# A change to a kernel

A Trainium2 kernel in raw Bass. Each change is traced through the code before it is run; then its result is given, and at the end why.

## The inputs

From the reference program:

~~~python
kernel_name = 'mk_decoder_preln_d4_seqx_r8_71f38a'
~~~

The reference program's inputs, by name, type and shape:

~~~text
x: float32 [32, 64, 128]
ctx_1024: float32 [32, 64, 128]
fside_BxS2_0: float32 [32, 64]
mask_BxS2_ff1: float32 [32, 64]
L0_attn_W: float32 [128, 384]
L0_attn_b: float32 [384]
L0_xattn_ig_kernel: float32 [384, 4]
L0_xattn_ig_bias: float32 [4]
L0_xattn_fg_kernel: float32 [384, 4]
L0_xattn_fg_bias: float32 [4]
L0_xattn_outnorm_weight: float32 [4, 32]
L0_ffn_clip_x: float32 [1]
L0_ffn_clip_down: float32 [1]
L0_ffn_w_gate: float32 [352, 128]
L0_ffn_w_up: float32 [352, 128]
L0_ffn_w_down: float32 [128, 352]
L1_attn_Wq: float32 [128, 128]
L1_attn_bq: float32 [128]
L1_attn_Wk: float32 [128, 128]
L1_attn_bk: float32 [128]
L1_attn_Wv: float32 [128, 128]
L1_attn_bv: float32 [128]
L1_attn_Wo: float32 [128, 128]
L1_attn_bo: float32 [128]
L1_attn_gamma: float32 [16]
L1_xattn_Wq: float32 [128, 128]
L1_xattn_Wk: float32 [128, 32]
L1_xattn_Wv: float32 [128, 32]
L1_xattn_Wo: float32 [128, 128]
L1_xattn_time_bias_weight: float32 []
L1_ffn_ln1_w: float32 [128]
L1_ffn_ln1_b: float32 [128]
L1_ffn_ln2_w: float32 [128]
L1_ffn_ln2_b: float32 [128]
L1_ffn_conv_w: float32 [128, 1, 3]
L1_ffn_attn_w: float32 [128, 384]
L1_ffn_proj_w: float32 [128, 128]
L1_ffn_router_w: float32 [128, 4]
L1_ffn_expert_wv: float32 [4, 128, 1024]
L1_ffn_expert_proj: float32 [4, 512, 128]
L2_attn_W_qkv: float32 [128, 384]
L2_xattn_W: float32 [128, 256]
L2_xattn_b: float32 [128]
L2_ffn_centroids: float32 [8, 128]
L2_ffn_W1: float32 [8, 128, 512]
L2_ffn_b1: float32 [8, 512]
L2_ffn_W2: float32 [8, 512, 128]
L2_ffn_b2: float32 [8, 128]
L3_attn_W_in: float32 [3072, 128]
L3_attn_b_in: float32 [3072]
L3_attn_W_out: float32 [128, 1024]
L3_attn_b_out: float32 [128]
L3_xattn_W_v: float32 [128, 128]
L3_xattn_b_v: float32 [128]
L3_xattn_W_k: float32 [128, 128]
L3_xattn_b_k: float32 [128]
L3_xattn_W_q: float32 [128, 128]
L3_xattn_b_q: float32 [128]
L3_xattn_W_o: float32 [128, 128]
L3_xattn_b_o: float32 [128]
L3_ffn_gate_w: float32 [64, 128]
L3_ffn_gate_b: float32 [64]
L3_ffn_expert_w: float32 [64, 128, 128]
L3_ffn_expert_b: float32 [64, 128]
~~~

## The kernel

This version passes the check below. Parts that the changes do not touch are left out, as marked.

~~~python
from contextlib import ExitStack
import numpy as np
import concourse.bass as bass
from concourse import mybir
from concourse.alu_op_type import AluOpType as ALU
ACT = mybir.ActivationFunctionType
F32 = mybir.dt.float32
BF16 = mybir.dt.bfloat16
I32 = mybir.dt.int32
AX = mybir.AxisListType.X
RMAX = bass.bass_isa.ReduceOp.max
NSEQ, SEQ, D = 32, 64, 128
P = 128
TILES = NSEQ * SEQ // P
TPG = 4
GROUPS = TILES // TPG
BPG = 2 * TPG
TOK = TPG * P
# ... lines 19 to 21 left out
E2, DFF2 = 8, 512
E3 = 64
# ... lines 24 to 41 left out
STEP0 = {"l1x": 0, "l1f": 8, "l3a": 16, "l3x": 24}
D_STEPS, D_SHIFTS = 32, 24
# ... lines 44 to 50 stand in the diff
        out[name] = (at, n)
        at += n
# ... lines 53 to 55 left out
        self.sem, self.per, self.made = sem, per, 0
    def at(self, g, k):
        return g * self.per + (k + 1)
class Own:
    def __init__(self, eng, sig, g):
        self.eng, self.sig, self.g, self.last = eng, sig, g, None
    def did(self, ins, sig=None):
        sig = sig or self.sig
        ins.then_inc(sig.sem, 1)
        self.last = (sig, sig.made)
        sig.made += 1
        return ins
    def sync(self):
        sig, k = self.last
        self.eng.wait_ge(sig.sem, sig.at(self.g, k))
class Banks:
# ... lines 72 to 75 left out
    def claim(self, pe, g, key, reader):
        u = len(self.claims)
        if u >= BANKS:
            before = self.claims[u - BANKS]
            self.wait_read(pe, g, before)
        self.claims.append(key)
        self.slot[key] = u % BANKS
        self.reader[key] = reader
        return self.psum[:, u % BANKS, :]
    def fill(self, key, ins):
        reader = self.reader[key]
        self.read_no[key] = (reader, self.counts[reader])
        self.counts[reader] += 1
        self.fill_no[key] = self.filled.made
        self.filled.made += 1
        ins.then_inc(self.filled.sem, 1)
    def wait_read(self, eng, g, key):
        reader, k = self.read_no[key]
        eng.wait_ge(self.read[reader].sem, self.read[reader].at(g, k))
    def take(self, eng, g, key):
        eng.wait_ge(self.filled.sem, self.filled.at(g, self.fill_no[key]))
        return self.psum[:, self.slot[key], :]
    def done(self, own, key, ins):
        reader, k = self.read_no[key]
        sig = self.read[reader]
        assert sig.made == k, (key, sig.made, k)
        own.did(ins, sig)
def build(nc, io, out, stop=99):
# ... lines 104 to 107 left out
    with ExitStack() as ctx:
# ... lines 109 to 111 left out
        def sig(name, per):
            if name not in sems:
                sems[name] = Signal(ctx.enter_context(nc.semaphore(name)), per)
            assert sems[name].per == per, name
            return sems[name]
# ... lines 117 to 120 left out
        C = {n: consts[:, o:o + k] for n, (o, k) in OC.items()}
# ... lines 122 to 124 left out
        x_all = sb("x_all", [P, TILES, D])
        xg = sb("xg", [P, TPG, D])
        y_g = sb("y_g", [P, TPG, D])
# ... lines 128 to 130 left out
        xnT = sb("xnT", [P, TOK])
        ctxT = sb("ctxT", [P, TOK])
# ... lines 133 to 150 left out
        t_a = sb("t_a", [P, 3, TOK])
# ... lines 152 to 170 left out
        b2sb = sb("b2sb", [E2, D])
        b3sb = sb("b3sb", [E3, D])
# ... lines 173 to 178 left out
        small = sb("small", [P, 8, 64])
# ... lines 180 to 183 left out
        bm3 = sb("bm3", [P, 4])
# ... lines 185 to 187 left out
        g4b, g4c, onehot, pick_f = (a.rearrange("p (j e) -> p j e", j=TPG) for a in
                                    (qT[:, 0:256], qT[:, 256:512], oT[:, 0:256], oT[:, 256:512]))
        picked = pick_f.bitcast(I32)
        gT = kT[0:E3, :]
        mlw = sb("mlw", [P, 10, 16])
        bigD = t_b[:, 0:2, :].rearrange("p a t -> p (a t)").rearrange("p (j n) -> p j n", j=TPG)
        oraw = region_c[:, 2048:2048 + TPG * 132].rearrange("p (j h d) -> p j h d", j=TPG, h=4)
# ... lines 195 to 197 left out
        def banks(phase, uses, act, dve):
            return Banks(sig(phase + "_psum_filled", uses), sig(phase + "_psum_read_by_act", act),
# ... lines 200 to 206 stand in the diff
        def wait_load(eng, name, g=0, n=1):
            eng.wait_ge(loaded(name, n).sem, loaded(name, n).at(g, 16 * n - 1))
        def settle(eng):
            eng.nop(nofuse=True)
# ... lines 211 to 216 left out
        def _(pe):
            ident = C["ident"]
            def mm(o, l, r, start=True, stop=True):
                return nc.tensor.matmul(o, l, r, start=start, stop=stop)
            def tr(o, i):
                n = i.shape[0]
                return nc.tensor.transpose(o, i, ident[0:n, 0:n])
            def tile(ap, j):
                return ap[:, P * j:P * j + P]
# ... lines 226 to 238 left out
            def full(B, g, key, w, rhs, reader):
                b = B.claim(pe, g, key, reader)
                B.fill(key, mm(b[:, :], w, rhs))
            def token_rows(B, g, key, lhs, rhs, n, reader="dve"):
                b = B.claim(pe, g, key, reader)
                for j in range(TPG):
                    ins = mm(b[:, n * j:n * j + n], tile(lhs, j), rhs)
                B.fill(key, ins)
# ... lines 247 to 268 left out
            def single_head(B, g, t, wqkv, n_ln, xn_sig, shift_exp):
# ... lines 270 to 284 left out
                for j in range(TPG):
                    ins = mm(b[:, P * j:P * j + P], probsT[:, 0, P * j:P * j + P], v_tm[:, j, :])
# ... lines 287 to 296 stand in the diff
                        for e in range(2):
# ... lines 298 to 310 stand in the diff
                def w_rows(j):
                    b = A_.claim(pe, g, ("l0x", "w", j), "dve")
                    A_.fill(("l0x", "w", j), mm(b[:, 0:256], C["blockones"], bigD[:, j, :]))
# ... lines 314 to 320 left out
                def outer(j):
# ... lines 322 to 324 left out
                    A_.wait_read(pe, g, ("l0x", "cT", j))
                    for p in range(2):
                        for e in range(2):
                            ins = mm(b[64 * e:64 * e + 64, 66 * p:66 * p + 66],
# ... lines 329 to 336 stand in the diff
                    if j == 0:
                        pe.wait_ge(sig("b_xq", 1).sem, sig("b_xq", 1).at(g, 0))
                    return t_a[:, 1, P * j:P * j + P]
                turn(B_, g, "xiT", src)
                B_.wait_read(pe, g, "xiT")
# ... lines 342 to 353 left out
            def values(g, t, src, w):
                b = D_.claim(pe, g, (t, "v"), "dve")
                for s in range(BPG):
                    for e in range(2):
                        ins = mm(b[64 * e:64 * e + 64, 64 * s:64 * s + 64], seq(src, s), w[:, 64 * e:64 * e + 64])
                D_.fill((t, "v"), ins)
            def mix(g, t, s, pT):
# ... lines 361 to 370 left out
                if i == 3:
                    D_.fill(key, ins)
            def project_out(g, t, w):
                D_.wait_read(pe, g, (t, "o", 1))
# ... lines 375 to 382 stand in the diff
                    r = slice(32 * i, 32 * i + 32)
                    for tt in range(2):
                        for e in range(2):
                            q = 2 * (2 * J + tt) + e
                            ins = mm(b[64 * e:64 * e + 64, 256 * tt:256 * tt + 256], seq(qT, q)[r, :],
                                     mT[r, :, SEQ * q:SEQ * q + SEQ])
                    D_.fill((t, "s", s), ins)
                def probs_turn(s):
                    b = D_.claim(pe, g, (t, "pT", s), "act")
                    pe.wait_ge(sig("d_exp", D_STEPS).sem, sig("d_exp", D_STEPS).at(g, STEP0[t] + s))
                    for p in range(4):
                        ins = tr(b[:, P * p:P * p + P], soft[:, s % 4, P * p:P * p + P])
                    D_.fill((t, "pT", s), ins)
                for i in range(12):
                    if i < 8:
                        scores(i)
                    if 2 <= i < 10:
                        probs_turn(i - 2)
                    if i >= 4:
                        s = i - 4
                        D_.wait_read(pe, g, (t, "pT", s))
                        if s == 0:
                            D_.wait_read(pe, g, (t, "v"))
                        mix(g, t, s, lambda tt, p, e: probsT[:, s % 4, 256 * tt + P * p + 64 * e:256 * tt + P * p + 64 * e + 64])
            with nc.tensor.Fori(0, GROUPS) as g:
# ... lines 408 to 416 left out
                for n in range(10):
# ... lines 418 to 426 left out
                    if n >= 2:
                        s = n - 2
                        D_.wait_read(pe, g, (t, "s", s))
# ... lines 430 to 442 stand in the diff
                CONV = sig("d_conv", 1)
# ... lines 444 to 451 left out
                for i, name in enumerate("qk"):
                    def src(j):
                        if i == 0:
# ... lines 455 to 461 stand in the diff
                D_.wait_read(pe, g, (t, "xnT"))
                token_rows(D_, g, (t, "router"), xnT, C["router"], E1)
# ... lines 464 to 494 left out
                for e in range(E2 + 1):
                    if e < E2:
                        for c in range(4):
                            full(D_, g, (t, "up", e, c), w2a_e[:, e, P * c:P * c + P], xnT[:, :], "act")
# ... lines 499 to 514 stand in the diff
                    t = ("l3a", hh)
# ... lines 516 to 529 left out
                    pe.wait_ge(QK.sem, QK.at(g, 8 * hh + 7))
# ... lines 531 to 543 left out
                    def probs_turn(j):
                        b = D_.claim(pe, g, (t, "pT", j), "act")
                        pe.wait_ge(sig("d_exp", D_STEPS).sem, sig("d_exp", D_STEPS).at(g, STEP0["l3a"] + 4 * hh + 2 * (j // 2) + 1))
# ... lines 547 to 569 left out
                    for j in range(TPG):
                        for c in range(4):
                            ins = mm(b[:, P * j:P * j + P], oT3[:, c, P * j:P * j + P],
# ... lines 573 to 584 stand in the diff
                D_.wait_read(pe, g, (t, "xnT"))
                token_rows(D_, g, (t, "gate"), xnT, C["gate3"], E3)
                wait_load(pe, "exp3", g)
# ... lines 588 to 605 stand in the diff
                if got != want:
                    print("BANKS", got, want)
        @block.scalar
        def _(act):
            def run(own, o, i, f=ACT.Copy, sig_=None, **k):
                own.did(nc.scalar.activation(o, i, f, **k), sig_)
            def evac(B, own, g, key, o, width=512, view=None, rows=slice(0, P), f=ACT.Identity, **k):
                b = B.take(act, g, key)[rows, 0:width]
                B.done(own, key, nc.scalar.activation(o, view(b) if view else b, f, **k))
            def masked(B, own, g, key, bias):
                b = B.take(act, g, key)
                for r in range(4):
                    ins = nc.scalar.activation(mT[:, r, :], b[:, :], ACT.Identity, scale=C["headmask"][:, r:r + 1],
                                               **({"bias": bias[:, r:r + 1]} if bias is not None else {}))
                    if r < 3:
                        own.did(ins)
                B.done(own, key, ins)
# ... lines 623 to 633 left out
            T = sig("setup_tdiff", 2)
            for i in range(2):
                act.wait_ge(T.sem, T.at(0, i))
                run(own, tbias[:, 8 * i:8 * i + 8, :], tbias[:, 8 * i:8 * i + 8, :], ACT.Ln,
                    sig("setup_tlog", 2), bias=1.0)
            with nc.scalar.Fori(0, GROUPS) as g:
                own = Own(act, sig("a_act", 1), g)
# ... lines 641 to 653 stand in the diff
                    run(own, soft[:, j, 0:256], soft[:, j, 0:256], ACT.Exp, DEX)
                def turned(j):
                    evac(A_, own, g, (t, "cT", j), probsT[:, j, 0:256], 256)
# ... lines 657 to 663 left out
            with nc.scalar.Fori(0, GROUPS) as g:
                own = Own(act, sig("b_act", 0), g)
                evac(B_, own, g, "xiT", xiT[:, :], bias=C_negmagic)
                for c in range(NCH0):
                    if c == 0:
                        act.wait_ge(sig("b_scales", 1).sem, 1)
                    evac(B_, own, g, ("gate", c), soft[0:FF0C, c, :], rows=slice(0, FF0C), f=ACT.Silu,
                         scale=wsc[0:FF0C, 8 + c:9 + c])
# ... lines 672 to 675 left out
            def softmax_heads(own, g, t):
                SH, EX = sig("d_shift", D_SHIFTS), sig("d_exp", D_STEPS)
                def exps(s):
                    if t == "l3x":
                        D_.wait_read(act, g, (t, "s", s))
                        run(own, soft[:, s % 4, :], soft[:, s % 4, :], ACT.Exp, EX, scale=SC8)
                    else:
                        act.wait_ge(SH.sem, SH.at(g, STEP0[t] + s))
                        run(own, soft[:, s % 4, :], soft[:, s % 4, :], ACT.Exp, EX)
                def turned(s):
                    evac(D_, own, g, (t, "pT", s), probsT[:, s % 4, :])
                for i in range(10):
                    if i < 8:
                        exps(i)
                    if i >= 2:
                        turned(i - 2)
            with nc.scalar.Fori(0, GROUPS) as g:
                own = Own(act, sig("d_act", D_OWN["act"]), g)
                t = "l1a"
                evac(D_, own, g, (t, "xnT"), xnT[:, :])
                masked(D_, own, g, (t, "q"), bm1)
# ... lines 697 to 705 stand in the diff
                evac(D_, own, g, (t, "xnT"), hpad[:, :, 2:SEQ + 2], view=lambda b: b.rearrange("p (s t) -> p s t", s=BPG),
                     scale=C["ln1w"], bias=C["ln1b"])
                evac(D_, own, g, (t, "q"), qT[:, :], scale=SC8)
# ... lines 709 to 723 left out
                for e in range(E2):
                    if e >= 2:
                        D_.take(act, g, (t, "down", e - 2))
# ... lines 727 to 733 stand in the diff
                    SH, EX = sig("d_shift", D_SHIFTS), sig("d_exp", D_STEPS)
                    def exps(j):
                        act.wait_ge(SH.sem, SH.at(g, STEP0["l3a"] + 4 * hh + j))
# ... lines 737 to 740 left out
                    def o_turned(j):
                        evac(D_, own, g, (t, "oT", j), oT3[:, :, P * j:P * j + P],
                             view=lambda b: b.rearrange("p (c t) -> p c t", c=4))
# ... lines 744 to 752 stand in the diff
                evac(D_, own, g, (t, "xnT"), xnT[:, :])
                evac(D_, own, g, (t, "oneT"), gT[:, :], rows=slice(0, E3))
        @block.vector
        def _(dve):
# ... lines 757 to 783 left out
            def heads(ap, h):
                return ap.rearrange("p (h d) -> p h d", h=h)
            def single_head(B, own, g, t, bv, dst, shift, exp):
# ... lines 787 to 807 left out
                for j in range(TPG):
                    ins = V.scalar_tensor_tensor(dst[:, j, :], b[:, P * j:P * j + P], small[:, 2, j:j + 1], dst[:, j, :],
                                                 ALU.mult, ALU.add)
                    if j < TPG - 1:
# ... lines 812 to 821 stand in the diff
            own.sync()
# ... lines 823 to 844 left out
            for i, w in enumerate((wg_nat, wu_nat)):
                sc = wsc[0:FF0C, 4 * i:4 * i + 4]
# ... lines 847 to 857 left out
            sc = wsc[:, 16:17]
# ... lines 859 to 882 left out
            with V.Fori(0, GROUPS) as g:
                own = Own(dve, sig("a_dve", D_OWN["a"]), g)
                XN = sig("a_xn", 12)
                own.did(V.tensor_copy(xg[:, :, :], x_all[:, bass.ds(g * TPG, TPG), :]))
                own.sync()
                norm(own, g, xg, xn, "a", 0, XN)
# ... lines 889 to 898 stand in the diff
                own.did(V.scalar_tensor_tensor(ml(0), gates[:, :, 4:8], -1.0, gates[:, :, 4:8], ALU.mult, ALU.max), sig("a_absf", 1))
                dve.wait_ge(sig("a_softplus", 1).sem, sig("a_softplus", 1).at(g, 0))
                own.did(V.scalar_tensor_tensor(ml(3), gates[:, :, 4:8], 0.0, ml(2), ALU.min, ALU.subtract), sig("a_logf", 1))
# ... lines 902 to 922 left out
                own.did(V.tensor_tensor(mlw[:, 8, :], mlw[:, 4, :], mlw[:, 6, :], ALU.add), sig("a_maxlog", 1))
# ... lines 924 to 961 stand in the diff
                settle(dve)
                own.did(V.tensor_copy(x_all[:, bass.ds(g * TPG, TPG), :], xg[:, :, :]))
                norm(own, g, xg, xn, "a", 3, XN)
# ... lines 965 to 979 left out
            with V.Fori(0, GROUPS) as g:
# ... lines 981 to 984 left out
                for c in range(NCH0):
                    b = B_.take(dve, g, ("up", c))
                    B_.wait_read(dve, g, ("gate", c))
# ... lines 988 to 1016 left out
            def values(own, g, t, bias):
                b = D_.take(dve, g, (t, "v"))
                for e in range(2):
                    r = slice(64 * e, 64 * e + 64)
                    o = vbd[r, :, :, e, 0:8]
                    i = b[r, :].rearrange("p (s q d) -> p s q d", s=BPG, q=8)
                    if bias is None:
                        ins = V.tensor_copy(o, i)
                    else:
                        ins = V.tensor_tensor(o, i, bc(bias[r, :].rearrange("p (q d) -> p q d", q=8).unsqueeze(1), [64, BPG, 8, 8]), ALU.add)
                    if e == 0:
                        own.did(ins)
                D_.done(own, (t, "v"), ins)
            def head_out(own, g, t, J):
                b = D_.take(dve, g, (t, "o", J))
                o = b[:, 0:288].rearrange("p (h d) -> p h d", h=32)
                dst = heads(o_tm[:, 2 * J:2 * J + 2, :].rearrange("p t d -> p (t d)"), 32)
                f = rs[:, J, :]
                if t == "l1a":
                    if J == 0:
                        dve.wait_ge(sig("decay_ready", 1).sem, 1)
                        own.did(V.tensor_copy(rs[:, :, :].rearrange("p a (t h) -> p (a t) h", t=2), bc(decay[:, :].unsqueeze(1), [P, 4, 16])))
                        own.sync()
                else:
# ... lines 1041 to 1053 stand in the diff
                m_all = bc(m.unsqueeze(3), [P, 2, 4, SEQ])
                if mask is None:
                    own.did(V.tensor_reduce(m, b, AX, ALU.max))
# ... lines 1057 to 1065 left out
            def softmax_heads(own, g, t):
                for i in range(8):
                    if t == "l1x":
                        mask = bc(tbias[:, bass.ds(g * TPG + 2 * (i // 4), 2), :].unsqueeze(2), [P, 2, 4, SEQ])
                    else:
                        mask = causal2 if t == "l1f" else None
                    soft_step(own, g, (t, "s", i), i % 4, soft[:, i % 4, :].rearrange("p (t h k) -> p t h k", t=2, h=4), mask)
                head_out(own, g, t, 0)
                head_out(own, g, t, 1)
            with V.Fori(0, GROUPS) as g:
                own = Own(dve, sig("d_dve", D_OWN["dve"]), g)
                XN = sig("d_xn", 4 * 10)
                own.did(V.tensor_copy(xg[:, :, :], x_all[:, bass.ds(g * TPG, TPG), :]))
                own.sync()
# ... lines 1080 to 1085 stand in the diff
                                                              bc(C["tri01"].unsqueeze(1), [P, 8, SEQ]), ALU.mult))
# ... lines 1087 to 1098 stand in the diff
                norm(own, g, y_g, xn, "d", 3, XN)
                D_.wait_read(dve, g, (t, "xnT"))
# ... lines 1101 to 1107 left out
                for i in range(2):
                    b = D_.take(dve, g, (t, "qk", i))
                    src = heads(b, 64)
                    dst = heads(t_b[:, i, :], 64)
                    tmp = heads(t_a[:, i, :], 64)
                    own.did(V.tensor_tensor(dst, src, bc(C["cos8"].unsqueeze(1), [P, 64, 8]), ALU.mult))
                    own.did(V.tensor_tensor(tmp[:, :, 0:4], src[:, :, 4:8], bc(C["sin8"][:, 0:4].unsqueeze(1), [P, 64, 4]), ALU.mult))
                    D_.done(own, (t, "qk", i), V.tensor_tensor(tmp[:, :, 4:8], src[:, :, 0:4], bc(C["sin8"][:, 4:8].unsqueeze(1), [P, 64, 4]), ALU.mult))
                    own.sync()
# ... lines 1117 to 1123 stand in the diff
                lg = g4[:, :, 0:E1]
                D_.done(own, (t, "router"), V.tensor_copy(lg, heads(b[:, 0:TPG * E1], TPG)))
# ... lines 1126 to 1149 left out
                wait_load(dve, "ctxT_d", g)
                own.did(V.tensor_reduce(small[:, 5, 0:BPG], heads(ctxT[:, :], BPG), AX, ALU.add))
                own.sync()
                own.did(V.tensor_scalar(heads(t_a[:, 0, :], BPG), bc(small[:, 5, 0:BPG].unsqueeze(2), [P, BPG, SEQ]), 1.0 / SEQ,
                                        None, ALU.mult), sig("d_ctxmean", 1))
# ... lines 1155 to 1161 stand in the diff
                D_.done(own, (t, "cent"), V.tensor_scalar(g4[:, :, 0:E2], heads(b[:, 0:TPG * E2], TPG), -1.0, 88.0, ALU.mult, ALU.min))
                own.sync()
                own.did(V.memset(small[:, 6, 0:1], 0.0), sig("d_cent", 1))
# ... lines 1165 to 1184 left out
                own.did(V.reciprocal(small[:, 3, 0:TPG], small[:, 2, 0:TPG]))
                own.sync()
                own.did(V.tensor_tensor(one2, one2, bc(small[:, 3, 0:TPG].unsqueeze(2), [P, TPG, E2]), ALU.mult), sig("d_gates2", 1))
# ... lines 1188 to 1196 stand in the diff
                    for k, names in enumerate((("b3q", "b3qs"), ("b3k", "b3ks"))):
                        for c in range(4):
                            n = 8 * hh + 4 * k + c
# ... lines 1200 to 1208 left out
                    for i in range(4):
                        b = D_.take(dve, g, (t, "v", i))
                        for e in range(2):
                            r = slice(64 * e, 64 * e + 64)
                            bias = C["b3v"][r, 256 * hh:256 * hh + 256].rearrange("p (q d) -> p q d", q=4)
# ... lines 1214 to 1221 left out
                    for j in range(TPG):
                        EX = sig("d_exp", D_STEPS)
                        dve.wait_ge(EX.sem, EX.at(g, STEP0["l3a"] + 4 * hh + 2 * (j // 2) + 1))
                        own.did(V.tensor_reduce(rs[:, j % 2, 0:8], heads(soft[:, j, :], 8), AX, ALU.add))
                        own.sync()
                        own.did(V.reciprocal(rs[:, j % 2, 8:16], rs[:, j % 2, 0:8]))
                        b = D_.take(dve, g, (t, "o", j))
# ... lines 1229 to 1240 stand in the diff
                D_.done(own, (t, "gate"), V.tensor_tensor(g4[:, :, :], heads(b[:, 0:TPG * E3], TPG),
                                                          bc(C["gate3b"].unsqueeze(1), [P, TPG, E3]), ALU.add))
# ... lines 1243 to 1245 left out
                own.did(V.tensor_copy(picked[:, :, :], onehot[:, :, :]), sig("d_pick", 1))
                own.sync()
                dve.wait_ge(sig("d_acc_zero", 1).sem, sig("d_acc_zero", 1).at(g, 0))
                for c in range(E3 // 4):
                    for j in range(TPG):
                        b = D_.take(dve, g, (t, "e", c, j))
                        if c:
                            D_.wait_read(dve, g, (t, "e", c - 1, j))
# ... lines 1254 to 1268 stand in the diff
            G = nc.gpsimd
            def root(own, g, ph, n):
                VS = sig(ph + "_var", N_NORMS[ph])
# ... lines 1272 to 1303 left out
            with G.Fori(0, GROUPS) as g:
# ... lines 1305 to 1314 left out
                for hh in range(2):
                    if hh:
                        D_.take(pool, g, (("l3a", 0), "s", TPG - 1))
                    for k in range(2):
                        for c in range(4):
                            n = 8 * hh + 4 * k + c
                            D_.wait_read(pool, g, (("l3a", hh), "p", k, c, 1))
# ... lines 1322 to 1328 left out
        def _(sp):
            def dma(o, i, name, n=1):
                sp.dma_start(o, i).then_inc(loaded(name, n).sem, 16)
# ... lines 1332 to 1350 left out
            sp.wait_ge(sig("vbd0_blank", 1).sem, 1)
            load_vbd0(0)
            dma(wd[:, :], io["wd"], "wd")
# ... lines 1354 to 1360 stand in the diff
            wait_load(sp, "ctxT_a", GROUPS)
            load_ctxT("ctxT_d", 0)
            B_.take(sp, GROUPS - 1, ("up", NCH0 - 1))
# ... lines 1364 to 1366 left out
            with sp.Fori(0, GROUPS) as g:
                D_.take(sp, g, ("l1m", "down", E1 - 1))
                dma(region_a[:, :], io["e3"], "exp3")
                D_.take(sp, g, (("l3a", 1), "o", TPG - 1))
                load_exp2()
                D_.take(sp, g, ("l3x", "v"))
# ... lines 1373 to 1379 stand in the diff
            wait_load(sp, "exp2", GROUPS, 2)
            wait_load(sp, "exp1", GROUPS, 2)
            wait_load(sp, "b2b3", 0, 2)
            wait_load(sp, "out", GROUPS - 1)
# ... lines 1384 to 1412 left out
def kernel(**inputs):
# ... lines 1414 to 1426 left out
        return np.repeat(w.reshape(D, 4, 1, 8), 4, axis=2).reshape(D, D)
# ... lines 1428 to 1464 left out
    ctxT = np.concatenate([flat.T, flat[0:TOK].T], axis=1)
# ... lines 1466 to 1489 left out
~~~

## The check

Each version is built for the chip and then run in the instruction-level simulator with its race detector on. The run must end, and the outputs must be finite and agree with the reference within bounds. A version can fail by a data race, a semaphore race, a deadlock, NaN or inf, wrong values, a read of memory that it has not written, or a refusal by the build. The simulator fills memory that was never written with NaN and refuses most reads of bytes that still belong to an earlier tile.

## Change 1, to the kernel above

~~~diff
--- before.py
+++ after.py
@@ -44,7 +44,7 @@
 SC64 = 64.0 ** -0.5
 N_NORMS = {"a": 4, "d": 11}
 D_BANKS = (324, 115, 209)
-D_OWN = {"a": 50, "act": 12, "dve": 235, "pool": 12}
+D_OWN = {"a": 52, "act": 12, "dve": 234, "pool": 12}
 def offsets(parts):
     at, out = 0, {}
     for name, n in parts:
@@ -200,7 +200,7 @@
                          sig(phase + "_psum_read_by_dve", dve), psum)
         def bc(ap, shape):
             return ap.to_broadcast(shape)
-        S_, A_, B_, C_, D_ = (banks("setup", 9, 0, 9), banks("a", 26, 17, 9), banks("b", 9, 5, 4),
+        S_, A_, B_, C_, D_ = (banks("setup", 9, 0, 9), banks("a", 27, 17, 10), banks("b", 9, 5, 4),
                               banks("c", 1, 0, 1), banks("d", *D_BANKS))
         def loaded(name, n=1):
             return sig("loaded_" + name, 16 * n)
@@ -287,10 +287,12 @@
                 B.fill((t, "o"), ins)
             with nc.tensor.Fori(0, GROUPS) as g:
                 single_head(A_, g, "l0a", C["w0_qkv"], 0, sig("a_xn", 12), sig("a_exp", 1))
+                wait_load(pe, "ctxT_a", g)
+                token_rows(A_, g, ("l0x", "ctx_gates"), ctxT, C["w0_gates"][:, 8:16], 8)
                 norm_turn(A_, g, ("l0x", "xnT"), sig("a_xn", 12), 1)
                 A_.wait_read(pe, g, ("l0x", "xnT"))
-                wait_load(pe, "ctxT_a", g)
-                for h in range(4):
+                token_rows(A_, g, ("l0x", "gates"), xnT, C["w0_gates"][:, 0:8], 8)
+                def head_scores(h):
                     b = A_.claim(pe, g, ("l0x", "qk", h), "act")
                     r = slice(32 * h, 32 * h + 32)
                     for j in range(TPG):
@@ -298,13 +300,7 @@
                             ins = mm(b[64 * e:64 * e + 64, 64 * j:64 * j + 64], seq(xnT, 2 * j + e)[r, :],
                                      seq(ctxT, 2 * j + e)[r, :])
                     A_.fill(("l0x", "qk", h), ins)
-                b = A_.claim(pe, g, ("l0x", "gates"), "dve")
-                for j in range(TPG):
-                    o = b[:, 8 * j:8 * j + 8]
-                    mm(o, tile(xnT, j), C["w0_gates"][:, 0:8], True, False)
-                    mm(o, tile(ctxT, j), C["w0_gates"][:, 8:16], False, False)
-                    ins = mm(o, tile(ctxT, j), C["w0_gates"][:, 16:24], False, True)
-                A_.fill(("l0x", "gates"), ins)
+                head_scores(0); head_scores(1)
                 b = A_.claim(pe, g, ("l0x", "cum"), "dve")
                 pe.wait_ge(sig("a_logf", 1).sem, sig("a_logf", 1).at(g, 0))
                 A_.fill(("l0x", "cum"), mm(b[:, 0:16], C["tri_bd"], mlw[:, 3, :]))
@@ -329,8 +325,9 @@
                                      probsT[:, j, P * p + 64 * e:P * p + 64 * e + 64],
                                      vbd0[:, 2 * j + e, p, :, :])
                     A_.fill(("l0x", "o", j), ins)
+                head_scores(2)
                 pe.wait_ge(sig("a_wdiag", 1).sem, sig("a_wdiag", 1).at(g, 0))
-                w_rows(0); w_rows(1); w_rows(2); w_rows(3)
+                w_rows(0); head_scores(3); w_rows(1); w_rows(2); w_rows(3)
                 cT(0); cT(1); outer(0); cT(2); outer(1); cT(3); outer(2); outer(3)
             with nc.tensor.Fori(0, GROUPS) as g:
                 def src(j):
@@ -375,8 +372,8 @@
                 turn(D_, g, (t, "oT"), lambda j: o_tm[:, j, :])
                 D_.wait_read(pe, g, (t, "oT"))
                 token_rows(D_, g, (t, "out"), oT, w, D)
-            def softmax_heads(g, t, v_src):
-                D_.wait_read(pe, g, (t, "k"))
+            def softmax_heads(g, t, last):
+                D_.wait_read(pe, g, (t, last))
                 def scores(s):
                     J, i = divmod(s, 4)
                     b = D_.claim(pe, g, (t, "s", s), "dve")
@@ -430,13 +427,13 @@
                         mix(g, t, s, lambda tt, p, e: probsT[:, s % 4, P * (2 * tt + e) + 64 * p:P * (2 * tt + e) + 64 * p + 64])
                 project_out(g, t, C["w1o"])
                 t = "l1x"
+                wait_load(pe, "ctxT_d", g)
+                full(D_, g, (t, "k"), C["x1k"], ctxT[:, :], "act")
+                values(g, t, ctxT, C["x1v"])
                 norm_turn(D_, g, (t, "xnT"), XN, 1)
-                wait_load(pe, "ctxT_d", g)
                 D_.wait_read(pe, g, (t, "xnT"))
                 full(D_, g, (t, "q"), C["x1q"], xnT[:, :], "act")
-                full(D_, g, (t, "k"), C["x1k"], ctxT[:, :], "act")
-                values(g, t, ctxT, C["x1v"])
-                softmax_heads(g, t, None)
+                softmax_heads(g, t, "q")
                 project_out(g, t, C["x1o"])
                 t = "l1f"
                 norm_turn(D_, g, (t, "xnT"), XN, 2)
@@ -455,7 +452,7 @@
                             pe.wait_ge(ROPE.sem, ROPE.at(g, j // 2))
                         return t_b[:, j // 2, 256 * (j % 2) + P * i:256 * (j % 2) + P * i + P]
                     turn(D_, g, (t, name), src)
-                softmax_heads(g, t, None)
+                softmax_heads(g, t, "k")
                 project_out(g, t, C["f1o"])
                 t = "l1m"
                 norm_turn(D_, g, (t, "xnT"), XN, 3)
@@ -499,16 +496,18 @@
                     if e >= 1:
                         D_.wait_read(pe, g, (t, "up", e - 1, 3))
                         down(e - 1, w2b_e)
-                b = D_.claim(pe, g, (t, "gT"), "act")
-                pe.wait_ge(sig("d_gates2", 1).sem, sig("d_gates2", 1).at(g, 0))
-                for j in range(TPG):
-                    ins = tr(b[0:E2, P * j:P * j + P], g4c[:, j, 0:E2])
-                D_.fill((t, "gT"), ins)
-                b = D_.claim(pe, g, (t, "bias"), "dve")
-                D_.wait_read(pe, g, (t, "gT"))
-                for j in range(TPG):
-                    ins = mm(b[:, P * j:P * j + P], gT[0:E2, P * j:P * j + P], b2sb[:, :])
-                D_.fill((t, "bias"), ins)
+                    if e == 2:
+                        b = D_.claim(pe, g, (t, "gT"), "act")
+                        pe.wait_ge(sig("d_gates2", 1).sem, sig("d_gates2", 1).at(g, 0))
+                        for j in range(TPG):
+                            ins = tr(b[0:E2, P * j:P * j + P], g4c[:, j, 0:E2])
+                        D_.fill((t, "gT"), ins)
+                    if e == 3:
+                        b = D_.claim(pe, g, (t, "bias"), "dve")
+                        D_.wait_read(pe, g, (t, "gT"))
+                        for j in range(TPG):
+                            ins = mm(b[:, P * j:P * j + P], gT[0:E2, P * j:P * j + P], b2sb[:, :])
+                        D_.fill((t, "bias"), ins)
                 norm_turn(D_, g, ("l3a", "xnT"), XN, 7)
                 D_.wait_read(pe, g, ("l3a", "xnT"))
                 for hh in range(2):
@@ -573,12 +572,12 @@
                                      C["w3o"][:, P * (4 * hh + c):P * (4 * hh + c) + P], c == 0, c == 3)
                     D_.fill((t, "out"), ins)
                 t = "l3x"
+                full(D_, g, (t, "k"), C["x3k"], ctxT[:, :], "act")
+                values(g, t, ctxT, C["x3v"])
                 norm_turn(D_, g, (t, "xnT"), XN, 8)
                 D_.wait_read(pe, g, (t, "xnT"))
                 full(D_, g, (t, "q"), C["x3q"], xnT[:, :], "act")
-                full(D_, g, (t, "k"), C["x3k"], ctxT[:, :], "act")
-                values(g, t, ctxT, C["x3v"])
-                softmax_heads(g, t, None)
+                softmax_heads(g, t, "q")
                 project_out(g, t, C["x3o"])
                 t = "l3m"
                 norm_turn(D_, g, (t, "xnT"), XN, 9)
@@ -588,18 +587,20 @@
                 for c in range(E3 // 4):
                     for j in range(TPG):
                         full(D_, g, (t, "e", c, j), tile(xnT, j), w3_e[:, 512 * c:512 * c + 512], "dve")
-                b = D_.claim(pe, g, (t, "oneT"), "act")
-                PICK = sig("d_pick", 1)
-                pe.wait_ge(PICK.sem, PICK.at(g, 0))
-                settle(pe)
-                for j in range(TPG):
-                    ins = tr(b[0:E3, P * j:P * j + P], onehot[:, j, :])
-                D_.fill((t, "oneT"), ins)
-                b = D_.claim(pe, g, (t, "bias"), "dve")
-                D_.wait_read(pe, g, (t, "oneT"))
-                for j in range(TPG):
-                    ins = mm(b[:, P * j:P * j + P], gT[0:E3, P * j:P * j + P], b3sb[:, :])
-                D_.fill((t, "bias"), ins)
+                    if c == 4:
+                        b = D_.claim(pe, g, (t, "oneT"), "act")
+                        PICK = sig("d_pick", 1)
+                        pe.wait_ge(PICK.sem, PICK.at(g, 0))
+                        settle(pe)
+                        for j in range(TPG):
+                            ins = tr(b[0:E3, P * j:P * j + P], onehot[:, j, :])
+                        D_.fill((t, "oneT"), ins)
+                    if c == 5:
+                        b = D_.claim(pe, g, (t, "bias"), "dve")
+                        D_.wait_read(pe, g, (t, "oneT"))
+                        for j in range(TPG):
+                            ins = mm(b[:, P * j:P * j + P], gT[0:E3, P * j:P * j + P], b3sb[:, :])
+                        D_.fill((t, "bias"), ins)
             for B in (S_, A_, B_, C_, D_):
                 got = (len(B.claims), B.counts["act"], B.counts["dve"])
                 want = (B.filled.per, B.read["act"].per, B.read["dve"].per)
@@ -641,13 +642,13 @@
                 single_head(A_, own, g, "l0a", sig("a_shift", 1), sig("a_exp", 1), C["b0q"], C["b0k"])
                 t = "l0x"
                 evac(A_, own, g, (t, "xnT"), xnT[:, :])
+                act.wait_ge(sig("a_absf", 1).sem, sig("a_absf", 1).at(g, 0))
+                run(own, mlw[:, 1, :], mlw[:, 0, :], ACT.Exp, scale=-1.0)
+                own.sync()
+                run(own, mlw[:, 2, :], mlw[:, 1, :], ACT.Ln, sig("a_softplus", 1), bias=1.0)
                 for h in range(4):
                     evac(A_, own, g, (t, "qk", h), probsT[:, :, 256 + 64 * h:320 + 64 * h], 256,
                          lambda b: b.rearrange("p (j n) -> p j n", j=TPG))
-                act.wait_ge(sig("a_absf", 1).sem, sig("a_absf", 1).at(g, 0))
-                run(own, mlw[:, 1, :], mlw[:, 0, :], ACT.Exp, scale=-1.0)
-                own.sync()
-                run(own, mlw[:, 2, :], mlw[:, 1, :], ACT.Ln, sig("a_softplus", 1), bias=1.0)
                 DSH, DEX = sig("a_dshift", 4), sig("a_dexp", 4)
                 def decay_exp(j):
                     act.wait_ge(DSH.sem, DSH.at(g, j))
@@ -697,9 +698,9 @@
                 evac(D_, own, g, (t, "k"), kT[:, :], bias=C["b1k"])
                 evac(D_, own, g, (t, "oT"), oT[:, :])
                 t = "l1x"
+                masked(D_, own, g, (t, "k"), None)
                 evac(D_, own, g, (t, "xnT"), xnT[:, :])
                 evac(D_, own, g, (t, "q"), qT[:, :], scale=SC8)
-                masked(D_, own, g, (t, "k"), None)
                 softmax_heads(own, g, t)
                 evac(D_, own, g, (t, "oT"), oT[:, :])
                 t = "l1f"
@@ -727,7 +728,8 @@
                     for c in range(4):
                         evac(D_, own, g, (t, "up", e, c), acts[:, e % 2, c, :], f=ACT.Gelu,
                              bias=C["b1g"][:, 4 * e + c:4 * e + c + 1])
-                evac(D_, own, g, (t, "gT"), gT[0:E2, :], rows=slice(0, E2))
+                    if e == 2:
+                        evac(D_, own, g, (t, "gT"), gT[0:E2, :], rows=slice(0, E2))
                 evac(D_, own, g, ("l3a", "xnT"), xnT[:, :])
                 for hh in range(2):
                     t = ("l3a", hh)
@@ -744,9 +746,9 @@
                     exps(0); exps(1); turned(0); exps(2); exps(3); turned(1); turned(2); o_turned(0); turned(3)
                     o_turned(1); o_turned(2); o_turned(3)
                 t = "l3x"
+                masked(D_, own, g, (t, "k"), bm3)
                 evac(D_, own, g, (t, "xnT"), xnT[:, :])
                 evac(D_, own, g, (t, "q"), qT[:, :], bias=C["b3xq"])
-                masked(D_, own, g, (t, "k"), bm3)
                 softmax_heads(own, g, t)
                 evac(D_, own, g, (t, "oT"), oT[:, :])
                 t = "l3m"
@@ -812,10 +814,12 @@
                         own.did(ins)
                 B.done(own, (t, "o"), ins)
                 own.sync()
-            own = Own(dve, sig("setup_dve", 23), 0)
+            own = Own(dve, sig("setup_dve", 24), 0)
             wait_load(dve, "consts")
             wait_load(dve, "wa")
             own.did(V.memset(gm[:, 0:4], 0.0))
+            wg = C["w0_gates"]
+            own.did(V.tensor_tensor(wg[:, 8:16], wg[:, 8:16], wg[:, 16:24], ALU.add))
             own.did(V.tensor_scalar(small[:, 0, 0:TILES], C["mask"], -1.0, 1e9, ALU.add, ALU.mult))
             b = S_.take(dve, 0, "ct")
             S_.done(own, "ct", V.tensor_copy(small[:, 1, 0:TILES], b[:, 0:TILES]))
@@ -889,10 +893,13 @@
                 single_head(A_, own, g, "l0a", C["b0v"], xg, sig("a_shift", 1), sig("a_exp", 1))
                 norm(own, g, xg, xn, "a", 1, XN)
                 t = "l0x"
+                ctx_gates, gates = (small[:, i, 0:32].rearrange("p (j k) -> p j k", j=TPG) for i in (5, 4))
+                b = A_.take(dve, g, (t, "ctx_gates"))
+                A_.done(own, (t, "ctx_gates"), V.tensor_tensor(ctx_gates, b[:, 0:32].rearrange("p (j k) -> p j k", j=TPG),
+                                                               bc(C["gate0b"].unsqueeze(1), [P, TPG, 8]), ALU.add))
                 b = A_.take(dve, g, (t, "gates"))
-                gates = small[:, 4, 0:32].rearrange("p (j k) -> p j k", j=TPG)
-                A_.done(own, (t, "gates"), V.tensor_tensor(gates, b[:, 0:32].rearrange("p (j k) -> p j k", j=TPG),
-                                                           bc(C["gate0b"].unsqueeze(1), [P, TPG, 8]), ALU.add))
+                own.sync()
+                A_.done(own, (t, "gates"), V.tensor_tensor(gates, b[:, 0:32].rearrange("p (j k) -> p j k", j=TPG), ctx_gates, ALU.add))
                 own.sync()
                 def ml(i):
                     return mlw[:, i, :].rearrange("p (j h) -> p j h", j=TPG)
@@ -924,38 +931,37 @@
                 weigh(2); weigh(3)
                 sc = 32.0 ** -0.5
                 A_.wait_read(dve, g, (t, "o", 3))
-                own.did(V.scalar_tensor_tensor(ml(7), oraw[:, :, :, 32], -1.0, oraw[:, :, :, 32], ALU.mult, ALU.max))
-                dve.wait_ge(sig("a_expmax", 1).sem, sig("a_expmax", 1).at(g, 0))
-                own.sync()
-                own.did(V.scalar_tensor_tensor(mlw[:, 7, :], mlw[:, 7, :], sc, mlw[:, 9, :], ALU.mult, ALU.max))
-                own.sync()
-                own.did(V.tensor_scalar(mlw[:, 7, :], mlw[:, 7, :], 1e-6, None, ALU.add))
-                own.sync()
-                own.did(V.reciprocal(mlw[:, 7, :], mlw[:, 7, :]))
-                own.sync()
-                own.did(V.tensor_scalar(mlw[:, 7, :], mlw[:, 7, :], sc, None, ALU.mult))
-                own.sync()
                 h = heads(t_a[:, 0, :], 16)
                 sq = heads(t_a[:, 1, :], 16)
+                o16 = oraw[:, :, :, 0:32].rearrange("p j h d -> p (j h) d")
                 def per_head(i):
                     return bc(mlw[:, i, :].unsqueeze(2), [P, 16, 32])
-                own.did(V.tensor_tensor(h, oraw[:, :, :, 0:32].rearrange("p j h d -> p (j h) d"), per_head(7), ALU.mult))
-                own.sync()
-                own.did(V.tensor_reduce(mlw[:, 6, :], h, AX, ALU.add))
-                own.sync()
+                own.did(V.scalar_tensor_tensor(ml(7), oraw[:, :, :, 32], -1.0, oraw[:, :, :, 32], ALU.mult, ALU.max))
+                own.did(V.tensor_reduce(mlw[:, 6, :], o16, AX, ALU.add))
+                dve.wait_ge(sig("a_expmax", 1).sem, sig("a_expmax", 1).at(g, 0))
+                own.sync()
+                own.did(V.scalar_tensor_tensor(mlw[:, 7, :], mlw[:, 7, :], sc, mlw[:, 9, :], ALU.mult, ALU.max))
                 own.did(V.tensor_scalar(mlw[:, 6, :], mlw[:, 6, :], 1.0 / 32.0, None, ALU.mult))
                 own.sync()
-                own.did(V.tensor_tensor(h, h, per_head(6), ALU.subtract))
-                own.sync()
+                own.did(V.tensor_scalar(mlw[:, 7, :], mlw[:, 7, :], 1e-6, None, ALU.add))
+                own.did(V.tensor_tensor(h, o16, per_head(6), ALU.subtract))
+                own.sync()
+                own.did(V.reciprocal(mlw[:, 7, :], mlw[:, 7, :]))
                 own.did(V.tensor_tensor(sq, h, h, ALU.mult))
                 own.sync()
+                own.did(V.tensor_scalar(mlw[:, 7, :], mlw[:, 7, :], sc, None, ALU.mult))
                 own.did(V.tensor_reduce(mlw[:, 8, :], sq, AX, ALU.add))
                 own.sync()
-                own.did(V.tensor_scalar(mlw[:, 8, :], mlw[:, 8, :], 1.0 / 32.0, 1e-6, ALU.mult, ALU.add), sig("a_var", N_NORMS["a"]))
+                own.did(V.tensor_tensor(mlw[:, 6, :], mlw[:, 7, :], mlw[:, 7, :], ALU.mult))
+                own.sync()
+                own.did(V.scalar_tensor_tensor(mlw[:, 8, :], mlw[:, 8, :], 1.0 / 32.0, mlw[:, 6, :], ALU.mult, ALU.mult))
+                own.sync()
+                own.did(V.tensor_scalar(mlw[:, 8, :], mlw[:, 8, :], 1e-6, None, ALU.add), sig("a_var", N_NORMS["a"]))
+                own.did(V.tensor_tensor(heads(t_a[:, 0, :], 4), heads(t_a[:, 0, :], 4), bc(C["onw"].unsqueeze(1), [P, TPG, D]), ALU.mult))
                 dve.wait_ge(sig("a_rstd", N_NORMS["a"]).sem, sig("a_rstd", N_NORMS["a"]).at(g, 2))
-                own.did(V.tensor_tensor(h, h, per_head(0), ALU.mult))
-                own.sync()
-                own.did(V.tensor_tensor(heads(t_a[:, 0, :], 4), heads(t_a[:, 0, :], 4), bc(C["onw"].unsqueeze(1), [P, TPG, D]), ALU.mult))
+                own.did(V.tensor_tensor(mlw[:, 7, :], mlw[:, 7, :], mlw[:, 0, :], ALU.mult))
+                own.sync()
+                own.did(V.tensor_tensor(h, h, per_head(7), ALU.mult))
                 own.sync()
                 own.did(V.tensor_tensor(xg[:, :, :], xg[:, :, :], heads(t_a[:, 0, :], 4), ALU.add))
                 own.sync()
@@ -1041,13 +1047,14 @@
                     own.did(V.reciprocal(f, o[:, :, 8]))
                     own.sync()
                 D_.done(own, (t, "o", J), V.tensor_tensor(dst, o[:, :, 0:8], bc(f.unsqueeze(2), [P, 32, 8]), ALU.mult))
-            def add_out(own, g, key, dst, bias):
+            def add_out(own, g, key, dst):
                 b = D_.take(dve, g, key)
                 D_.done(own, key, V.tensor_tensor(dst[:, :, :], dst[:, :, :], heads(b, TPG), ALU.add))
                 own.sync()
-                if bias is not None:
-                    own.did(V.tensor_tensor(dst[:, :, :], dst[:, :, :], bc(bias.unsqueeze(1), [P, TPG, D]), ALU.add))
-                    own.sync()
+            def add_bias(own, dst, bias):
+                own.sync()
+                own.did(V.tensor_tensor(dst[:, :, :], dst[:, :, :], bc(bias.unsqueeze(1), [P, TPG, D]), ALU.add))
+                own.sync()
             def soft_step(own, g, key, slot, s, mask):
                 b = D_.take(dve, g, key).rearrange("p (t h k) -> p t h k", t=2, h=4)
                 m = mx[:, slot, :].rearrange("p (t h) -> p t h", t=2)
@@ -1080,6 +1087,7 @@
                 t = "l1a"
                 norm(own, g, xg, xn, "d", 0, XN)
                 values(own, g, t, C["b1v"])
+                add_bias(own, xg, C["b1o"])
                 for n in range(8):
                     b = D_.take(dve, g, (t, "s", n))
                     D_.done(own, (t, "s", n), V.tensor_tensor(heads(probsT[:, n % 4, :], 8), heads(b, 8),
@@ -1087,12 +1095,12 @@
                     if n == 5:
                         head_out(own, g, t, 0)
                 head_out(own, g, t, 1)
-                add_out(own, g, (t, "out"), xg, C["b1o"])
+                add_out(own, g, (t, "out"), xg)
                 t = "l1x"
                 norm(own, g, xg, xn, "d", 1, XN)
                 values(own, g, t, None)
                 softmax_heads(own, g, t)
-                add_out(own, g, (t, "out"), xg, None)
+                add_out(own, g, (t, "out"), xg)
                 t = "l1f"
                 norm(own, g, xg, y_g, "d", 2, None)
                 own.sync()
@@ -1117,7 +1125,7 @@
                     own.did(V.tensor_tensor(dst, dst, tmp, ALU.add), sig("d_rope8", 2))
                 values(own, g, t, None)
                 softmax_heads(own, g, t)
-                add_out(own, g, (t, "out"), y_g, None)
+                add_out(own, g, (t, "out"), y_g)
                 t = "l1m"
                 norm(own, g, y_g, xn, "d", 4, XN)
                 b = D_.take(dve, g, (t, "router"))
@@ -1155,7 +1163,8 @@
                 norm(own, g, xg, xn, "d", 5, XN)
                 single_head(D_, own, g, "l2a", None, xg, sig("d_shift2", 1), sig("d_exp2", 1))
                 norm(own, g, xg, xn, "d", 6, XN)
-                add_out(own, g, ("l2x", "out"), xg, C["x2bias"])
+                add_bias(own, xg, C["x2bias"])
+                add_out(own, g, ("l2x", "out"), xg)
                 t = "l2m"
                 norm(own, g, xg, xn, "d", 7, XN)
                 b = D_.take(dve, g, (t, "cent"))
@@ -1188,9 +1197,12 @@
                 own.sync()
                 for e in range(E2):
                     combine(e, xg, g4c)
-                own.sync()
-                add_out(own, g, (t, "bias"), xg, None)
+                    if e == 2:
+                        own.sync()
+                        add_out(own, g, (t, "bias"), xg)
+                own.sync()
                 norm(own, g, xg, xn, "d", 8, XN)
+                add_bias(own, xg, C["b3o"])
                 QK = sig("d_rope64", 16)
                 for hh in range(2):
                     t = ("l3a", hh)
@@ -1229,12 +1241,13 @@
                         own.sync()
                         D_.done(own, (t, "o", j), V.tensor_tensor(heads(o3[:, j, :], 8), heads(b, 8),
                                                                   bc(rs[:, j % 2, 8:16].unsqueeze(2), [P, 8, 64]), ALU.mult))
-                    add_out(own, g, (t, "out"), xg, C["b3o"] if hh else None)
+                    add_out(own, g, (t, "out"), xg)
                 t = "l3x"
                 norm(own, g, xg, xn, "d", 9, XN)
                 values(own, g, t, C["b3xv"])
+                add_bias(own, xg, C["b3xo"])
                 softmax_heads(own, g, t)
-                add_out(own, g, (t, "out"), xg, C["b3xo"])
+                add_out(own, g, (t, "out"), xg)
                 t = "l3m"
                 norm(own, g, xg, xn, "d", 10, XN)
                 b = D_.take(dve, g, (t, "gate"))
@@ -1254,15 +1267,14 @@
                         settle(dve)
                         D_.done(own, (t, "e", c, j), V.copy_predicated(
                             heads(soft[:, j, :], 4), bc(picked[:, j, 4 * c:4 * c + 4].unsqueeze(2), [P, 4, D]), heads(b, 4)))
+                    if c == 5:
+                        add_out(own, g, (t, "bias"), xg)
                 own.sync()
                 acc = heads(t_a[:, 0, :], TPG)
                 for j in range(TPG):
                     own.did(V.tensor_reduce(acc[:, j, :], soft[:, j, :].rearrange("p (a d) -> p d a", a=4), AX, ALU.add))
                 own.sync()
-                own.did(V.tensor_tensor(acc, acc, xg[:, :, :], ALU.add))
-                b = D_.take(dve, g, (t, "bias"))
-                own.sync()
-                D_.done(own, (t, "bias"), V.tensor_tensor(x_all[:, bass.ds(g * TPG, TPG), :], heads(b, TPG), acc, ALU.add))
+                own.did(V.tensor_tensor(x_all[:, bass.ds(g * TPG, TPG), :], xg[:, :, :], acc, ALU.add), sig("d_x_done", 1))
                 own.sync()
         @block.gpsimd
         def _(pool):
@@ -1354,7 +1366,7 @@
             dma(b2sb[:, :], io["b2"], "b2b3", 2)
             dma(b3sb[:, :], io["b3"], "b2b3", 2)
             with sp.Fori(0, GROUPS) as g:
-                A_.take(sp, g, ("l0x", "gates"))
+                A_.take(sp, g, ("l0x", "qk", 3))
                 load_ctxT("ctxT_a", g + 1)
                 A_.take(sp, g, ("l0x", "o", TPG - 1))
                 load_vbd0(g + 1)
@@ -1373,7 +1385,7 @@
                 load_ctxT("ctxT_d", g + 1)
                 D_.take(sp, g, ("l3m", "e", E3 // 4 - 1, TPG - 1))
                 load_exp1()
-                D_.wait_read(sp, g, ("l3m", "bias"))
+                sp.wait_ge(sig("d_x_done", 1).sem, sig("d_x_done", 1).at(g, 0))
                 dma(x_out[:, bass.ds(g * TPG, TPG), :], x_all[:, bass.ds(g * TPG, TPG), :], "out")
             wait_load(sp, "vbd0", GROUPS, 4)
             wait_load(sp, "ctxT_d", GROUPS)
~~~

### Trace

1. Hunks in order.
- D_OWN: a 50→52, dve 235→234. Banks a: 26/17/9→27/17/10.
- PE phase a: new `ctx_gates` claim, `gates` moved ahead of the scores, `head_scores` split (0, 1 before `cum`; 2 before `w_rows(0)`; 3 after it).
- PE phase d: l1x and l3x `k`, `v` ahead of `xnT`; `softmax_heads` waits on a named key; l2m `gT`/`bias` at e==2/3; l3m `oneT`/`bias` at c==4/5.
- ACT: softplus ahead of the qk evacuations; `masked` k first; `gT` at e==2.
- DVE setup: `wg[:, 8:16] += wg[:, 16:24]`, count 24.
- DVE phase a: `ctx_gates` in `small[:, 5]`; the head-norm tail is rearranged in mlw 6, 7, 8.
- DVE phase d: `add_bias` split out; l2m and l3m bias adds moved; final write signals `d_x_done`.
- SP: ctxT_a reload follows `qk 3`; the output DMA waits on `d_x_done`.

2. Phase a bank count. single_head takes 7 claims (u=0..6). Then ctx_gates 7, xnT 8, gates 9, qk0 10, qk1 11, cum 12, qk2 13, w0 14, qk3 15, w1–w3 16–18, cT0 19, cT1 20, o0 21, cT2 22, o1 23, cT3 24, o2 25, o3 26. That is 27. The added reader is DVE, so 9→10, and ACT stays 17.

3. Does `B.done`'s assertion `sig.made == k` hold in phase a? DVE fill order: ctx_gates, gates, cum, w0–w3. DVE reads ctx_gates, then gates, with the rest unchanged. ACT fills: xnT, qk0–3, then cT and o; ACT reads xnT, qk0–3 and on. The orders agree.

4. Bank waits (u-8, taking 8 banks): qk3 waits for ctx_gates, w1 for xnT, w2 for gates, w3 for qk0, cT0 for qk1, o0 for qk2, o1 for qk3, o3 for w3. Each is read earlier in the chain. The first eight claims of the next trip have no claim wait. Their first write follows `norm_turn`'s a_xn of trip g+1, which DVE raises after `A_.wait_read(dve, g, (t, "o", 3))`. Bank 7, now ctx_gates, is covered too.

5. Can ACT and PE block each other? ACT waits a_absf before qk0. That needs gates, which needs only the xnT evacuation, already done. PE waits a_logf before cum, which needs ACT's softplus, now ahead of the qk reads. PE then waits a_wdiag before qk3, so a DVE wait on qk3 ahead of a_wdiag would be a cycle. Those DVE lines are left out; the printed lines show no such wait.

6. Previously a_softplus followed the qk evacuations. What orders DVE's use of qk now? `decay_exp` is issued after all four evacuations on ACT, whose queue is strict FIFO, and the weights need a_dexp. The body of `weigh` is left out; nothing printed uses qk without that exponent.

7. Folded gate weights: DVE waits `wait_load(dve, "wa")`, then adds in place. PE reads `C["w0_gates"][:, 8:16]` after single_head, behind a_xn, which follows setup's `own.sync()` on a running count that includes this add. ctx·(w1+w2) equals the old two accumulations. In token_rows four matmuls start in one bank; a later first_mm clears bits but no data, and nothing accumulates afterwards. The local name `wg` could hide an outer `wg` used in unprinted setup lines; printed DVE lines use only `wg_nat`, `wu_nat`. This remains unseen.

8. ctxT_a reload: the last ctxT readers in a trip are now the qk3 matmuls, and matmuls complete in order, so `A_.take(sp, g, ("l0x", "qk", 3))` covers ctx_gates and qk0–3. Trip g+1 waits `ctxT_a` before ctx_gates.

9. DVE gates: ctx_gates is written, then `own.sync()`, then read into gates; slots 5 and 4 are distinct.

10. Head-norm tail. `mlw6` is reduced before the a_expmax wait. Could ACT still read it? The printed max-log result is mlw 8, which is overwritten only after that wait. Syncs separate |n| and sum; max and mean; +1e-6 and h−mean; reciprocal and h²; ·sc and sum; mlw7²; var·s²/32; +1e-6. Then `onw` multiplies h while the root runs, mlw7 is multiplied by mlw0 after a_rstd, and a sync on the same count covers both writes. Algebra: mean and centring are linear in s, and variance scales by s², so the epsilon keeps its place. Own counts: old 14, new 16, so 50→52.

11. l1x/l3x. PE fills for ACT: k, xnT, q; ACT reads `masked` k, xnT, q. DVE: out, v, s0.., matching. `softmax_heads(..., "q")` waits the later ACT read, so mT is complete; l1f keeps "k". Does writing mT early clobber a reader? `masked` takes k, filled after the previous `out` matmuls, and so after every earlier PE read. PE's ctxT_d wait moved ahead of k. SP still follows l3x v, and k precedes v. DVE's ctxT sum is earlier too, because PE's l3a work already waited on later DVE signals.

12. `add_bias`. After norms 0, 6, 8, 9 it begins with a sync and alters xg once xn is formed; nothing printed shows another engine reading xg. Four adds before, four after. Removing `acc + xg` gives −1, hence 234.

13. l2m. PE order: up2×4, down1, gT, up3×4, down2, bias, up4. ACT: up2, gT, up3. DVE: combine 0, 1, 2, bias, combine 3. Bank waits: gT on up1 c2, bias on up2 c3, up4 c0 on down1, up4 c1 on gT. None awaits something later. gates2 is made before the combines. The removed block held the gates2 wait and the gT read wait; both move with it. xg is synced on both sides of the add.

14. l3m. After e(4,·) oneT, after e(5,·) bias; DVE adds bias after c==5's four reads, so the orders match. PICK comes before DVE's expert loop, so e(2,·) waiting for e(0,·) makes no cycle. The last eight claims are now e(14,·) and e(15,·), read by DVE before the next trip's d_xn. The final add follows a sync of the reductions; `d_x_done` at g+1 releases the DMA.

15. Forecast. Counts, read orders and waits all close on printed lines. The riskiest new access is the qk reads by DVE now that softplus no longer follows them; ACT's FIFO order into a_dexp closes it. The name `wg` and whether DVE waits on qk in the left-out lines are the unseen remainder. A pass is expected.

Verdict before the run: it passes the check (chance of passing: 80 in 100).

### Result

The version passed the check.

## Why change 1 passed

A near version failed with a data race:

~~~text
RaceCondition: Single-core race (core 0)
WRITE(xg) without proper synchronization with prior op READ(xg) which is DVE instruction #685, but this WRITE is only synchronized with DVE instructions through #684.
Prior Instruction I-5140 : DVE TensorScalarPtr wait:S[d_rstd]>=R[DVE_tmp_5137] out=[dt.float32@xn_set:[[512, 128], [1, 128]]] in=[dt.float32@xg_set:[[512, 128], [1, 128]], dt.float32@mv_set:[[8, 128], [1, 1]], dt.float32@rstd_set:[[4, 128], [1, 1]]] op0=AluOpType.subtract reverse0=False op1=AluOpType.mult reverse1=False apply_transpose=False is_tensor_scalar_addr=False is_scalar_tensor_tensor=False is_tensor_tensor_scan=False negate_second_output=False  update:S[d_xn]++1
[cut]
~~~

From that version to this one:

~~~diff
--- before.py
+++ after.py
@@ -1053,4 +1053,5 @@
                 own.sync()
             def add_bias(own, dst, bias):
+                own.sync()
                 own.did(V.tensor_tensor(dst[:, :, :], dst[:, :, :], bc(bias.unsqueeze(1), [P, TPG, D]), ALU.add))
                 own.sync()
~~~

The easiest place to break is the new `add_bias`, which writes `xg` in place with no PSUM wait. `add_out` starts with `D_.take`; `add_bias` has no such wait. Its first line, `own.sync()`, waits for the last DVE instruction counted through `own`.

The near version lacks only that line. Its message names a DVE `TensorScalarPtr` that reads `xg`, writes `xn` and raises `d_xn`, which fits the closing step of `norm`. A later write of `xg` was synchronized only through #684, and that read is #685. The message does not name the call. Likely it is one placed directly after a norm: `C["x2bias"]` after norm 6, or `C["b3o"]` after norm 8.

In the passing kernel before the change, these adds stood inside `add_out`, after `D_.take`, the PSUM add and its `own.sync()`.

The rule comes from the message: DVE program order alone does not order a write after an earlier DVE read of the same bytes. The Trainium skill measures stale reads after writes on one engine. It gives no such measurement for a write after a read, so harm on a chip from the near version is unclear (not run).

Elsewhere the steps from 26/17/9 to 27/17/10 in the bank counts, and from 50 to 52 and 235 to 234 in the own counts, agree with the printed lines; the full totals also count left-out lines.

The trace in hindsight. The forecast was right. Step 12 decided the place the near version breaks: `add_bias` "begins with a sync". It did not spell out the read by `norm` that this sync orders, and step 15 ranked the qk reads as riskier.

Step 5 is false in "needs only the xnT evacuation": DVE's `gates` also needs `ctx_gates`, hence the `ctxT_a` load, and an `own.sync()`. No cycle follows from that.

Step 10 asks about mlw 6 but answers with mlw 8. The printed reader of mlw 6 ahead of that reduce is DVE's own `tensor_tensor` into mlw 8.

Steps 5, 6 and 7 rested on left-out lines (whether DVE waits on qk there, `weigh`, an outer `wg`), and step 10 partly did. So step 15's "all close on printed lines" is false, and its own last sentences on the unseen remainder contradict it. The pass settles these for the simulator.

To carry over. When an in-place add is moved out of a helper that waited on PSUM and placed after an operation reading the same buffer, check that a semaphore wait covers that read, even when both instructions run on the Vector engine.
